# A change to a kernel

A Trainium2 kernel in raw Bass. Each change is traced through the code before it is run; then its result is given, and at the end why.

## The inputs

From the reference program:

~~~python
kernel_name = 'mk_dlrm_tower_d1_rec_r8_3c10ce'
~~~

The reference program's inputs, by name, type and shape:

~~~text
dense_ctx: float32 [2048, 16]
ids: int32 [2048, 39]
tbl_0: float32 [1000, 64]
tbl_1: float32 [12500, 64]
tbl_2: float32 [125000, 64]
tbl_3: float32 [12500, 64]
tbl_4: float32 [1000, 64]
tbl_5: float32 [1250, 64]
tbl_6: float32 [1250, 64]
tbl_7: float32 [125000, 64]
tbl_8: float32 [1250, 64]
tbl_9: float32 [12500, 64]
tbl_10: float32 [125000, 64]
tbl_11: float32 [1000, 64]
tbl_12: float32 [12500, 64]
tbl_13: float32 [12500, 64]
tbl_14: float32 [12500, 64]
tbl_15: float32 [1000, 64]
tbl_16: float32 [1250, 64]
tbl_17: float32 [1000, 64]
tbl_18: float32 [1000, 64]
tbl_19: float32 [12500, 64]
tbl_20: float32 [1000, 64]
tbl_21: float32 [1000, 64]
tbl_22: float32 [12500, 64]
tbl_23: float32 [1000, 64]
tbl_24: float32 [1000, 64]
tbl_25: float32 [1250, 64]
tbl_26: float32 [1000, 64]
tbl_27: float32 [1250, 64]
tbl_28: float32 [1000, 64]
tbl_29: float32 [1250, 64]
tbl_30: float32 [1000, 64]
tbl_31: float32 [1000, 64]
tbl_32: float32 [1000, 64]
tbl_33: float32 [1000, 64]
tbl_34: float32 [1250, 64]
tbl_35: float32 [1000, 64]
tbl_36: float32 [1000, 64]
tbl_37: float32 [1000, 64]
tbl_38: float32 [1000, 64]
W_top1: float32 [757, 512]
b_top1: float32 [512]
W_top2: float32 [512, 256]
b_top2: float32 [256]
W_top3: float32 [256, 1]
~~~

## The kernel

This version passes the check below. Parts that the changes do not touch are left out, as marked.

~~~python
import concourse.bass as bass
from concourse import mybir
from contextlib import ExitStack
VOCABS = [1000, 12500, 125000, 12500, 1000, 1250, 1250, 125000, 1250, 12500, 125000, 1000, 12500,
          12500, 12500, 1000, 1250, 1000, 1000, 12500, 1000, 1000, 12500, 1000, 1000, 1250, 1000,
          1250, 1000, 1250, 1000, 1000, 1000, 1000, 1250, 1000, 1000, 1000, 1000]
BATCH = 2048
DIM = 64
P = 128
NF = len(VOCABS)
NPAIR = NF * (NF - 1) // 2
NDENSE = 16
H1, H2 = 512, 256
R = 32
KINDS = [dict(vocab=1000, q=32, fpg=4), dict(vocab=1250, q=40, fpg=3)]
A_FIELDS = [f for f, v in enumerate(VOCABS) if v == 1000]
B_FIELDS = [f for f, v in enumerate(VOCABS) if v == 1250]
SMALL = A_FIELDS + B_FIELDS
NS = len(SMALL)
GROUPS = []
for fields, kind in ((A_FIELDS, KINDS[0]), (B_FIELDS, KINDS[1])):
    for first in range(0, len(fields), kind["fpg"]):
# ... lines 23 to 25 left out
NG = len(GROUPS)
NGA = sum(g[0] == 32 for g in GROUPS)
MEDIUM = [f for f, v in enumerate(VOCABS) if v == 12500]
MR, MQ = 100, 125
NM = 1
MPITCH = 128
DENSE_MEDIUM = MEDIUM[:NM]
GATHERED = MEDIUM[NM:] + [f for f, v in enumerate(VOCABS) if v == 125000]
NGAT = len(GATHERED)
ORDER = SMALL + DENSE_MEDIUM + GATHERED
NL = NS + NM
POS = {f: i for i, f in enumerate(ORDER)}
TILES = BATCH // P
CHUNK = 256
TPC = CHUNK // P
CHUNKS = BATCH // CHUNK
SLOTS = 2
RING = 4
KC = (NPAIR + NDENSE + P - 1) // P
LAST_PAIRS = NPAIR - (KC - 1) * P
LAST_K = LAST_PAIRS + NDENSE
PARTS = 3
QK = 64 + NS
SK = PARTS * NF
ROUND = 12582912.0
NCOL = NM * MR + NG * R
def tower(nc, ids_sample, ids_field, rows_a, rows_b, medium, gathered, dense_t, w1, b1, w2, b2, w3,
          c_field, c_part, c_pow2, c_onehot, c_select, c_ident, y_out):
    fp32, bf16, fp16 = mybir.dt.float32, mybir.dt.bfloat16, mybir.dt.float16
    fp32r, i32, u32 = mybir.dt.float32r, mybir.dt.int32, mybir.dt.uint32
    ALU = mybir.AluOpType
    ACT = mybir.ActivationFunctionType
    AX = mybir.AxisListType
    ctx = ExitStack()
    with ctx:
        def sb(name, shape, dt):
            return ctx.enter_context(nc.sbuf_tensor(name, shape, dt))
        def sem(name):
            return ctx.enter_context(nc.semaphore(name))
# ... lines 65 to 73 left out
        w1_raw = stage[:, 0:KC * H1].rearrange("p (c n) -> p c n", n=H1)
# ... lines 75 to 85 left out
        bits = sb("bits", [P, NS, 5], i32)
        mbits = sb("mbits", [P, NM, 7], i32)
        index = sb("index", [P, SLOTS, TPC, NGAT], i32)
        grows = sb("grows", [P, SLOTS, TPC, NGAT, DIM], fp32)
        s_raw = sb("s_raw", [P, TPC, NF], fp32)
# ... lines 91 to 93 left out
        rowv = sb("rowv", [P, 2, CHUNK], fp32)
# ... lines 95 to 100 left out
        w2_hi = sb("w2_hi", [P, H1 // P, H2], fp32r)
        w2_lo = sb("w2_lo", [P, H1 // P, H2], fp32r)
        w3_s = sb("w3_s", [P, H2 // P], fp32)
        b1_s = sb("b1_s", [P, H1 // P], fp32)
        b2_s = sb("b2_s", [P, H2 // P], fp32)
        h1_raw = sb("h1_raw", [P, H1 // P, CHUNK], fp32)
        h1_hi = sb("h1_hi", [P, H1 // P, CHUNK], fp32r)
        h1_lo = sb("h1_lo", [P, H1 // P, CHUNK], fp32r)
        h2_s = sb("h2_s", [P, H2 // P, CHUNK], fp32)
        y_s = sb("y_s", [1, CHUNK], fp32)
        ps = ctx.enter_context(nc.psum_tensor("ps", [P, 8, 512], fp32))
        X = [ps[:, 3 * i:3 * i + 3, :].rearrange("p b n -> p (b n)") for i in range(2)]
        B_H1, B_ROW, B_COL, B_H2 = 3, 5, 6, 7
        B_Y = B_H1
        def h1_ps(m):
            return ps[:, B_H1 + m // 2, m % 2 * CHUNK:(m % 2 + 1) * CHUNK]
        ld_ids = sem("ld_ids")
        ld_ids_s = sem("ld_ids_s")
        ld_field = sem("ld_field")
# ... lines 120 to 122 left out
        ld_select = sem("ld_select")
        ld_ident = sem("ld_ident")
        ld_rows = [sem(f"ld_rows{g}") for g in range(NG)]
        ld_middle = [sem(f"ld_middle{i}") for i in range(2)]
        ld_small_w = sem("ld_small_w")
        ld_w = sem("ld_w")
# ... lines 129 to 140 left out
        w_lo_ready = sem("w_lo_ready")
        looked_mm = sem("looked_mm")
        bits_ready = sem("bits_ready")
        small_step = sem("small_step")
        middle_step = sem("middle_step")
        picked = sem("picked")
        index_ready = sem("index_ready")
        gathered_in = [sem(f"gathered_in{s}") for s in range(SLOTS)]
        grows_used = [sem(f"grows_used{s}") for s in range(SLOTS)]
# ... lines 150 to 154 left out
        rowv_ready = sem("rowv_ready")
# ... lines 156 to 158 left out
        h1_ready = sem("h1_ready")
        h1_hi_ready = sem("h1_hi_ready")
        h1_lo_ready = sem("h1_lo_ready")
        h2_ready = sem("h2_ready")
        h2_relu = sem("h2_relu")
        y_ready = sem("y_ready")
        y_copied = sem("y_copied")
        y_stored = sem("y_stored")
        QB = BATCH // 512
        M1, M2 = H1 // P, H2 // P
        NZ = (KC + 1) // 2
        NSW = 4
        NW = 3
        block = ctx.enter_context(nc.Block())
        @block.sync
        def _(sp):
            nc.sync.sem_inc(y_stored, 16)
            sp.dma_start(ids_f, ids_field).then_inc(ld_ids, 16)
            sp.dma_start(field_c[:, :], c_field).then_inc(ld_field, 16)
            sp.dma_start(onehot_w[:, :, :], c_onehot).then_inc(ld_onehot, 16)
            sp.dma_start(part_c[:, :], c_part).then_inc(ld_part, 16)
            half = MR // 2 * DIM
            for m in range(NM):
                for i in range(2):
                    if m:
                        sp.wait_ge(middle_used, 2 * (m - 1) + i + 1)
                    sp.dma_start(stage[0:MQ, i * half:(i + 1) * half],
                                 medium[m, :, i * half:(i + 1) * half]).then_inc(ld_middle[i], 16)
            for g, (q, n, first, used) in enumerate(GROUPS):
                if g >= RING:
                    sp.wait_ge(rows_used, g - RING + 1)
                at = (first - len(A_FIELDS)) * q
                src = rows_a[g, :, :] if g < NGA else rows_b[at:at + used, :]
                sp.dma_start(rows[0:used, g % RING, :], src).then_inc(ld_rows[g], 16)
            sp.dma_start(ident[:, :], c_ident).then_inc(ld_ident, 16)
            sp.wait_ge(middle_used, 2 * NM)
            sp.dma_start(w1_raw[:, 0:KC - 1, :],
                         w1[0:(KC - 1) * P, :].rearrange("(c p) n -> p c n", p=P)).then_inc(ld_w, 16)
            sp.dma_start(w1_raw[0:LAST_K, KC - 1, :], w1[(KC - 1) * P:NPAIR + NDENSE, :]).then_inc(ld_w, 16)
            sp.dma_start(select_w[:, :, :], c_select).then_inc(ld_select, 16)
            sp.dma_start(w2_raw, w2.rearrange("(c p) n -> p c n", p=P)).then_inc(ld_w, 16)
            sp.dma_start(z_last[LAST_PAIRS:LAST_K, :], dense_t).then_inc(ld_small_w, 16)
            sp.dma_start(b1_s[:, :], b1).then_inc(ld_small_w, 16)
            sp.dma_start(b2_s[:, :], b2).then_inc(ld_small_w, 16)
            sp.dma_start(w3_s[:, :], w3).then_inc(ld_small_w, 16)
            with nc.sync.Fori(0, CHUNKS) as c:
                sp.wait_ge(y_copied, c + 2)
                sp.dma_start(y_out[:, bass.ds(c * CHUNK, CHUNK)], y_s[:, :]).then_inc(y_stored, 16)
            sp.wait_ge(y_stored, 16 * CHUNKS + 16)
        @block.gpsimd
        def _(pool):
            pool.wait_ge(ld_ids_s, 16)
            with nc.gpsimd.Fori(0, CHUNKS // SLOTS) as it:
                for s in range(SLOTS):
                    pool.wait_ge(grows_used[s], it + 1)
                    nc.gpsimd.tensor_copy(
                        index[:, s, :, :], ids_s[:, bass.ds(it * (SLOTS * TPC) + s * TPC, TPC), NL:NF]
                    ).then_inc(index_ready, 1)
                    pool.wait_ge(index_ready, s + 1)
                    for t in range(TPC):
                        for j in range(NGAT):
                            nc.gpsimd.indirect_dma_start(
                                out=grows[:, s, t, j, :], out_offset=None, in_=gathered[j],
                                in_offset=bass.IndirectOffsetOnAxis(ap=index[:, s, t, j:j + 1].bitcast(u32), axis=0),
                            ).then_inc(gathered_in[s], 16)
                nc.gpsimd.sem_clear(index_ready)
        @block.scalar
        def _(act):
            nc.scalar.sem_inc(hot_ready, 1)
            nc.scalar.sem_inc(y_copied, 1)
            act.dma_start(ids_s[:, :, :], ids_sample).then_inc(ld_ids_s, 16)
            act.dma_start(pow2[:, :], c_pow2).then_inc(ld_pow2, 16)
            act.wait_ge(ld_part, 16)
            with nc.scalar.Fori(0, QB) as b:
                for g, (q, n, first, used) in enumerate(GROUPS):
                    act.wait_ge(bcast_ready, b * NG + g + 1)
                    nc.scalar.activation(hot[0:used, g, bass.ds(b * 512, 512)], ps[0:used, g % 7, :], ACT.Relu,
                                         bias=part_c[0:used, 10:11] if g < NGA else part_c[0:used, 11:12]
                                         ).then_inc(hot_ready, 1)
            act.wait_ge(ld_w, 16 * NW)
            nc.scalar.activation(w1_hi[:, 0:KC - 1, :], w1_raw[:, 0:KC - 1, :], ACT.Copy)
            nc.scalar.activation(w1_hi[0:LAST_K, KC - 1, :], w1_raw[0:LAST_K, KC - 1, :], ACT.Copy)
            nc.scalar.activation(w2_hi[:, :, :], w2_raw, ACT.Copy).then_inc(w_hi_ready, 1)
            act.wait_ge(ld_small_w, 16 * NSW)
            def parts_by_field(c):
                act.wait_ge(st_ready, c + 1)
                nc.scalar.activation(s_parts[:, :], ps[0:SK, B_COL, 0:CHUNK], ACT.Copy).then_inc(parts_ready, 1)
            def row_factor(c, k):
                act.wait_ge(select_ready, c * NZ + k + 1)
                if k < NZ - 1:
                    nc.scalar.activation(rowv[:, :, :], ps[:, B_ROW, :].rearrange("p (a n) -> p a n", a=2),
                                         ACT.Copy).then_inc(rowv_ready, 1)
                else:
                    nc.scalar.activation(rowv[:, 0, :], ps[:, B_ROW, 0:CHUNK], ACT.Copy)
                    nc.scalar.activation(rowv[0:LAST_PAIRS, 1, :], ps[0:LAST_PAIRS, B_ROW, CHUNK:],
                                         ACT.Copy).then_inc(rowv_ready, 1)
                act.wait_ge(z_ready, c * NZ + k + 1)
                if k < NZ - 1:
                    nc.scalar.activation(z_hi[:, 2 * k:2 * k + 2, :], z_raw[:, :, :], ACT.Copy).then_inc(z_hi_ready, 1)
                else:
                    nc.scalar.activation(z_hi[:, KC - 2, :], z_raw[:, 0, :], ACT.Copy)
                    nc.scalar.activation(z_hi[0:LAST_K, KC - 1, :], z_last[:, bass.ds(c * CHUNK, CHUNK)],
                                         ACT.Copy).then_inc(z_hi_ready, 1)
            def layers(c, last):
                row_factor(c, 1)
                row_factor(c, 2)
                for pair in range(M1 // 2):
                    act.wait_ge(h1_ready, c * (M1 // 2) + pair + 1)
                    for m in (2 * pair, 2 * pair + 1):
                        nc.scalar.activation(h1_raw[:, m, :], h1_ps(m), ACT.Relu, bias=b1_s[:, m:m + 1])
                        ins = nc.scalar.activation(h1_hi[:, m, :], h1_ps(m), ACT.Relu, bias=b1_s[:, m:m + 1])
                    ins.then_inc(h1_hi_ready, 1)
                if not last:
                    parts_by_field(c + 1)
                    row_factor(c + 1, 0)
                act.wait_ge(h2_ready, c + 1)
                for m in range(M2):
                    nc.scalar.activation(h2_s[:, m, :], ps[:, B_H2, m * CHUNK:(m + 1) * CHUNK], ACT.Relu,
                                         bias=b2_s[:, m:m + 1]).then_inc(h2_relu, 1)
                act.wait_ge(y_ready, c + 1)
                act.wait_ge(y_stored, (c + 1) * 16)
                nc.scalar.activation(y_s[:, :], ps[0:1, B_Y, 0:CHUNK], ACT.Copy).then_inc(y_copied, 1)
            parts_by_field(0)
            row_factor(0, 0)
            with nc.scalar.Fori(0, CHUNKS - 1) as c:
                layers(c, False)
            layers(CHUNKS - 1, True)
        @block.vector
        def _(dve):
            chain = [0]
            def link(ins):
                chain[0] += 1
                ins.then_inc(prep, 1)
                dve.wait_ge(prep, chain[0])
            nc.vector.sem_inc(mhot_ready, 1)
# ... lines 294 to 319 left out
            def sum_group(g):
                used = GROUPS[g][3]
                dve.wait_ge(ld_rows[g], 16)
                nc.vector.tensor_reduce(sums[0:used, NM * MR + g * R:NM * MR + (g + 1) * R],
                                        rows[0:used, g % RING, :].rearrange("p (r d) -> p r d", d=DIM), AX.X,
                                        ALU.add).then_inc(rows_used, 1)
            def cut_sums(g0, g1, lo, fpg, mask):
                hi = NM * MR + g1 * R
                link(nc.vector.tensor_copy(sum_parts[:, 0, lo:hi], sums[:, lo:hi]))
                link(nc.vector.tensor_tensor(rest[:, lo:hi], sums[:, lo:hi], sum_parts[:, 0, lo:hi], ALU.subtract))
                link(nc.vector.tensor_copy(sum_parts[:, 1, lo:hi], rest[:, lo:hi]))
                link(nc.vector.tensor_tensor(sum_parts[:, 2, lo:hi], rest[:, lo:hi], sum_parts[:, 1, lo:hi],
                                             ALU.subtract))
                small = sum_parts[:, :, NM * MR:].rearrange("p a (g r) -> p a g r", r=R)
                for f in range(fpg):
                    ins = nc.vector.tensor_scalar(blocks[:, :, g0:g1, f * R:(f + 1) * R], small[:, :, g0:g1, :],
                                                  part_c[:, mask + f:mask + f + 1], None, ALU.mult)
                ins.then_inc(blocks_ready, 1)
            for g in range(NGA):
                sum_group(g)
            dve.wait_ge(rows_used, NGA)
            dve.wait_ge(middle_used, 2 * NM)
# ... lines 342 to 348 left out
                sum_group(g)
            dve.wait_ge(rows_used, NG)
            cut_sums(NGA, NG, NM * MR + NGA * R, 3, 5)
            dve.wait_ge(w_hi_ready, 1)
            nc.vector.tensor_tensor(w1_lo[:, 0:KC - 1, :], w1_raw[:, 0:KC - 1, :],
                                    w1_hi[:, 0:KC - 1, :].bitcast(fp32), ALU.subtract)
            nc.vector.tensor_tensor(w1_lo[0:LAST_K, KC - 1, :], w1_raw[0:LAST_K, KC - 1, :],
                                    w1_hi[0:LAST_K, KC - 1, :].bitcast(fp32), ALU.subtract)
            nc.vector.tensor_tensor(w2_lo[:, :, :], w2_raw, w2_hi[:, :, :].bitcast(fp32),
                                    ALU.subtract).then_inc(w_lo_ready, 1)
            dve.wait_ge(ld_pow2, 16)
            def pick(c, t, x):
                tile = c * TPC + t
                x_small = x[:, 0:NS * R].rearrange("p (f r) -> p f r", r=R)
                x_mid = x[:, NS * R:NS * R + NM * MPITCH].rearrange("p (m r) -> p m r", r=MPITCH)
                nc.vector.tensor_tensor(
                    bits[:, :, :],
                    ids_s[:, bass.ds(tile, 1), 0:NS].rearrange("p t f -> p (t f)").unsqueeze(2).broadcast_to([P, NS, 5]),
                    pow2[:, 0:5].unsqueeze(1).broadcast_to([P, NS, 5]), ALU.bitwise_and).then_inc(bits_ready, 1)
                dve.wait_ge(looked_mm, tile + 1)
                nc.vector.tensor_tensor(
                    mbits[:, :, :],
                    mlow[:, bass.ds(tile, 1), :].rearrange("p t m -> p (t m)").unsqueeze(2).broadcast_to([P, NM, 7]),
                    pow2[:, :].unsqueeze(1).broadcast_to([P, NM, 7]), ALU.bitwise_and).then_inc(bits_ready, 1)
                dve.wait_ge(bits_ready, 2)
                for step in range(7):
                    k = 64 >> step
                    n = min(k, MR - k)
                    if step > 0:
                        dve.wait_ge(middle_step, step)
                    nc.vector.copy_predicated(x_mid[:, :, 0:n], mbits[:, :, 6 - step:7 - step].broadcast_to([P, NM, n]),
                                              x_mid[:, :, k:k + n]).then_inc(middle_step, 1)
                    if step < 5:
                        k = 16 >> step
                        if step > 0:
                            dve.wait_ge(small_step, step)
                        nc.vector.copy_predicated(
                            x_small[:, :, 0:k], bits[:, :, 4 - step:5 - step].broadcast_to([P, NS, k]),
                            x_small[:, :, k:2 * k]).then_inc(small_step, 1)
                dve.wait_ge(small_step, 5)
                nc.vector.tensor_copy(s_raw[:, t, 0:NS], x_small[:, :, 0])
                dve.wait_ge(middle_step, 7)
                nc.vector.tensor_copy(s_raw[:, t, NS:NL], x_mid[:, :, 0]).then_inc(picked, 1)
                for step_sem in (bits_ready, small_step, middle_step):
                    nc.vector.sem_clear(step_sem)
            def sum_gathered(s, it):
                dve.wait_ge(gathered_in[s], (it + 1) * (16 * TPC * NGAT))
                nc.vector.tensor_reduce(s_raw[:, :, NL:NF], grows[:, s, :, :, :], AX.X,
                                        ALU.add).then_inc(grows_used[s], 1)
            def cut(c, s, it):
                dve.wait_ge(picked, (c + 1) * TPC)
                dve.wait_ge(grows_used[s], it + 2)
                first, second, third = (s_cut[:, :, a, :] for a in range(PARTS))
                nc.vector.tensor_copy(first, s_raw[:, :, :]).then_inc(cut_step, 1)
                dve.wait_ge(cut_step, c * 3 + 1)
                nc.vector.tensor_tensor(s_rest[:, :, :], s_raw[:, :, :], first, ALU.subtract).then_inc(cut_step, 1)
                dve.wait_ge(cut_step, c * 3 + 2)
                nc.vector.tensor_copy(second, s_rest[:, :, :]).then_inc(cut_step, 1)
                dve.wait_ge(cut_step, c * 3 + 3)
                nc.vector.tensor_tensor(third, s_rest[:, :, :], second, ALU.subtract).then_inc(cut_ready, 1)
            def products(c, k, first=False):
                if not first:
                    dve.wait_ge(z_lo_ready, c * NZ + k)
                dve.wait_ge(rowv_ready, c * NZ + k + 1)
                if k < NZ - 1:
                    nc.vector.tensor_tensor(z_raw[:, :, :], rowv[:, :, :],
                                            ps[:, B_COL, :].rearrange("p (a n) -> p a n", a=2),
                                            ALU.mult).then_inc(z_ready, 1)
                else:
                    nc.vector.tensor_tensor(z_raw[:, 0, :], rowv[:, 0, :], ps[:, B_COL, 0:CHUNK], ALU.mult)
                    nc.vector.tensor_tensor(z_last[0:LAST_PAIRS, bass.ds(c * CHUNK, CHUNK)], rowv[0:LAST_PAIRS, 1, :],
                                            ps[0:LAST_PAIRS, B_COL, CHUNK:], ALU.mult).then_inc(z_ready, 1)
                dve.wait_ge(z_hi_ready, c * NZ + k + 1)
                if k < NZ - 1:
                    nc.vector.tensor_tensor(z_lo[:, 2 * k:2 * k + 2, :], z_raw[:, :, :],
                                            z_hi[:, 2 * k:2 * k + 2, :].bitcast(fp32),
                                            ALU.subtract).then_inc(z_lo_ready, 1)
                else:
                    nc.vector.tensor_tensor(z_lo[:, KC - 2, :], z_raw[:, 0, :], z_hi[:, KC - 2, :].bitcast(fp32),
                                            ALU.subtract)
                    nc.vector.tensor_tensor(z_lo[0:LAST_K, KC - 1, :], z_last[:, bass.ds(c * CHUNK, CHUNK)],
                                            z_hi[0:LAST_K, KC - 1, :].bitcast(fp32),
                                            ALU.subtract).then_inc(z_lo_ready, 1)
            def hidden_rest(c):
                for pair in range(M1 // 2):
                    dve.wait_ge(h1_hi_ready, c * (M1 // 2) + pair + 1)
                    both = slice(2 * pair, 2 * pair + 2)
                    nc.vector.tensor_tensor(h1_lo[:, both, :], h1_raw[:, both, :], h1_hi[:, both, :].bitcast(fp32),
                                            ALU.subtract).then_inc(h1_lo_ready, 1)
            def step(c, s_next, it_next):
                last = s_next is None
                products(c, 1)
                if not last:
                    pick(c + 1, 0, X[0])
                products(c, 2)
                if not last:
                    pick(c + 1, 1, X[0])
                    sum_gathered(s_next, it_next)
                    cut(c + 1, s_next, it_next)
                hidden_rest(c)
                if not last:
                    products(c + 1, 0)
            sum_gathered(0, 0)
            pick(0, 0, X[0])
            pick(0, 1, X[1])
            cut(0, 0, 0)
            dve.wait_ge(ld_small_w, 16 * NSW)
            products(0, 0, first=True)
            with nc.vector.Fori(0, CHUNKS // SLOTS - 1) as it:
                for s in range(SLOTS):
                    step(it * SLOTS + s, (s + 1) % SLOTS, it + (s + 1) // SLOTS)
            step(CHUNKS - 2, SLOTS - 1, CHUNKS // SLOTS - 1)
            step(CHUNKS - 1, None, None)
        @block.tensor
        def _(pe):
            pe.wait_ge(ld_onehot, 16)
            pe.wait_ge(quot_ready, 1)
            with nc.tensor.Fori(0, QB) as b:
                for g, (q, n, first, used) in enumerate(GROUPS):
                    if g == 0:
                        pe.wait_ge(hot_ready, b * NG + 1)
                    elif g >= 7:
                        pe.wait_ge(hot_ready, b * NG + g - 5)
                    nc.tensor.matmul(ps[0:used, g % 7, :], onehot_w[:, g, 0:used], quot[:, bass.ds(b * 512, 512)],
                                     start=True, stop=True).then_inc(bcast_ready, 1)
            with nc.tensor.Fori(0, QB) as b:
                for m in range(NM):
# ... lines 476 to 480 left out
            def look_up_groups(c, t, x, g0, g1):
                at = (c * TPC + t) * P
                for g in range(g0, g1):
                    q, n, first, used = GROUPS[g]
                    for a in range(PARTS):
                        ins = nc.tensor.matmul(x[:, first * R:(first + n) * R], hot[0:used, g, bass.ds(at, P)],
                                               blocks[0:used, a, g, 0:n * R], start=a == 0, stop=a == PARTS - 1)
                return ins
            def look_up_middle(c, t, x):
                at = (c * TPC + t) * P
                for m in range(NM):
                    for a in range(PARTS):
                        nc.tensor.matmul(x[:, NS * R + m * MPITCH:NS * R + m * MPITCH + MR],
                                         hot[0:MQ, NG + m, bass.ds(at, P)],
                                         sum_parts[0:MQ, a, m * MR:(m + 1) * MR], start=a == 0, stop=a == PARTS - 1)
            def look_up(c, t):
                look_up_middle(c, t, X[0])
                look_up_groups(c, t, X[0], 0, NG).then_inc(looked_mm, 1)
            def transpose_sums(c):
                pe.wait_ge(cut_ready, c + 1)
                for t in range(TPC):
                    ins = nc.tensor.matmul(ps[0:SK, B_COL, t * P:(t + 1) * P],
                                           s_cut[:, t, :, :].rearrange("p a f -> p (a f)"), ident[:, :],
                                           start=True, stop=True)
                ins.then_inc(st_ready, 1)
            def select(c, k):
                if k == 0:
                    pe.wait_ge(parts_ready, c + 1)
                else:
                    pe.wait_ge(z_ready, c * NZ + k)
                for side, bank in ((0, B_ROW), (1, B_COL)):
                    for a in range(2):
                        kc = 2 * k + a
                        m = P if kc < KC - 1 else LAST_PAIRS
                        ins = nc.tensor.matmul(ps[0:m, bank, a * CHUNK:(a + 1) * CHUNK],
                                               select_w[:, side, kc * P:kc * P + m], s_parts[:, :],
                                               start=True, stop=True)
                ins.then_inc(select_ready, 1)
            def layer1(c, k):
                if k == 0:
                    pe.wait_ge(y_copied, c + 1)
                pe.wait_ge(z_lo_ready, c * NZ + k + 1)
                for kc in (2 * k, 2 * k + 1):
                    n = P if kc < KC - 1 else LAST_K
                    for m in range(M1):
                        to = slice(m * P, (m + 1) * P)
                        for i, (w, v) in enumerate(((w1_hi, z_hi), (w1_hi, z_lo), (w1_lo, z_hi))):
                            ins = nc.tensor.matmul(h1_ps(m), w[0:n, kc, to], v[0:n, kc, :],
                                                   start=kc == 0 and m % 2 == 0 and i == 0,
                                                   stop=kc == KC - 1 and i == 2, skip_group_check=True)
                        if kc == KC - 1 and m % 2:
                            ins.then_inc(h1_ready, 1)
            def layer2(c):
                for m in range(M2):
                    to = slice(m * P, (m + 1) * P)
                    for k in range(M1):
                        if m == 0 and k % 2 == 0:
                            pe.wait_ge(h1_lo_ready, c * (M1 // 2) + k // 2 + 1)
                        for i, (w, v) in enumerate(((w2_hi, h1_hi), (w2_hi, h1_lo), (w2_lo, h1_hi))):
                            ins = nc.tensor.matmul(ps[:, B_H2, m * CHUNK:(m + 1) * CHUNK], w[:, k, to], v[:, k, :],
                                                   start=k == 0 and i == 0, stop=k == M1 - 1 and i == 2)
                ins.then_inc(h2_ready, 1)
            def layer3(c):
                for k in range(M2):
                    pe.wait_ge(h2_relu, c * M2 + k + 1)
                    ins = nc.tensor.matmul(ps[0:1, B_Y, 0:CHUNK], w3_s[:, k:k + 1], h2_s[:, k, :],
                                           start=k == 0, stop=k == M2 - 1)
                ins.then_inc(y_ready, 1)
            def step(c, last):
                select(c, 1)
                if not last:
                    look_up(c + 1, 0)
                layer1(c, 0)
                if not last:
                    pe.wait_ge(picked, (c + 1) * TPC + 1)
                    look_up(c + 1, 1)
                select(c, 2)
                layer1(c, 1)
                layer1(c, 2)
                if not last:
                    transpose_sums(c + 1)
                    select(c + 1, 0)
                layer2(c)
                layer3(c)
            pe.wait_ge(blocks_ready, 1)
            for t in range(TPC):
                look_up_middle(0, t, X[t])
                look_up_groups(0, t, X[t], 0, NGA)
            pe.wait_ge(blocks_ready, 2)
            for t in range(TPC):
                look_up_groups(0, t, X[t], NGA, NG).then_inc(looked_mm, 1)
            pe.wait_ge(ld_ident, 16)
            transpose_sums(0)
            pe.wait_ge(ld_select, 16)
            select(0, 0)
            pe.wait_ge(w_lo_ready, 1)
            with nc.tensor.Fori(0, CHUNKS - 1) as c:
                step(c, False)
            step(CHUNKS - 1, True)
def kernel(**inputs):
    import numpy as np
    import ml_dtypes
# ... lines 583 to 585 left out
    arrays = {}
# ... lines 587 to 589 left out
    def filled(f, rows):
        table = np.asarray(inputs[f"tbl_{f}"])
        return np.concatenate([table, table[:rows - table.shape[0]]]).reshape(-1, R * DIM)
    arrays["rows_a"] = np.concatenate([filled(f, 32 * R) for f in A_FIELDS]).reshape(NGA, P, R * DIM)
    arrays["rows_b"] = np.concatenate([filled(f, 40 * R) for f in B_FIELDS])
    arrays["medium"] = np.stack([np.asarray(inputs[f"tbl_{f}"]).reshape(MQ, MR * DIM) for f in DENSE_MEDIUM])
    for j, f in enumerate(GATHERED):
        arrays[f"gathered_{j}"] = np.asarray(inputs[f"tbl_{f}"])
    arrays["dense_t"] = np.ascontiguousarray(np.asarray(inputs["dense_ctx"]).T)
    arrays["w1"] = np.asarray(inputs["W_top1"])
    arrays["b1"] = np.ascontiguousarray(np.asarray(inputs["b_top1"]).reshape(H1 // P, P).T)
    arrays["w2"] = np.asarray(inputs["W_top2"])
    arrays["b2"] = np.ascontiguousarray(np.asarray(inputs["b_top2"]).reshape(H2 // P, P).T)
    arrays["w3"] = np.ascontiguousarray(np.asarray(inputs["W_top3"]).reshape(H2 // P, P).T)
# ... lines 604 to 615 left out
    c_pow2 = np.tile(2 ** np.arange(7, dtype=np.int32), (P, 1)).astype(np.int32)
    c_onehot = np.zeros((QK, NG + NM, P), np.float16)
    for g, (q, n, first, used) in enumerate(GROUPS):
# ... lines 619 to 633 left out
    ap = {n: nc.dram_tensor(n, a.shape, mybir.dt.from_np(a.dtype), kind="ExternalInput").ap() for n, a in arrays.items()}
    y = nc.dram_tensor("y_out", (1, BATCH), mybir.dt.float32, kind="ExternalOutput").ap()
    tower(nc, ap["ids_sample"], ap["ids_field"], ap["rows_a"], ap["rows_b"], ap["medium"],
          [ap[f"gathered_{j}"] for j in range(NGAT)], ap["dense_t"], ap["w1"], ap["b1"], ap["w2"], ap["b2"],
          ap["w3"], ap["c_field"], ap["c_part"], ap["c_pow2"], ap["c_onehot"], ap["c_select"], ap["c_ident"], y)
    r = run_bass_kernel_spmd(nc, [arrays], core_ids=[0])
    return r.results[0]["y_out"].reshape(BATCH, 1)
~~~

## The check

Each version is built for the chip and then run in the instruction-level simulator with its race detector on. The run must end, and the outputs must be finite and agree with the reference within bounds. A version can fail by a data race, a semaphore race, a deadlock, NaN or inf, wrong values, a read of memory that it has not written, or a refusal by the build. The simulator fills memory that was never written with NaN and refuses most reads of bytes that still belong to an earlier tile.

## Change 1, to the kernel above

~~~diff
--- before.py
+++ after.py
@@ -43,13 +43,13 @@
 RING = 4
 KC = (NPAIR + NDENSE + P - 1) // P
 LAST_PAIRS = NPAIR - (KC - 1) * P
-LAST_K = LAST_PAIRS + NDENSE
+LAST_K = LAST_PAIRS + NDENSE + 1
 PARTS = 3
 QK = 64 + NS
 SK = PARTS * NF
 ROUND = 12582912.0
 NCOL = NM * MR + NG * R
-def tower(nc, ids_sample, ids_field, rows_a, rows_b, medium, gathered, dense_t, w1, b1, w2, b2, w3,
+def tower(nc, ids_sample, ids_field, rows_a, rows_b, medium, gathered, dense_t, w1, w2, b2, w3,
           c_field, c_part, c_pow2, c_onehot, c_select, c_ident, y_out):
     fp32, bf16, fp16 = mybir.dt.float32, mybir.dt.bfloat16, mybir.dt.float16
     fp32r, i32, u32 = mybir.dt.float32r, mybir.dt.int32, mybir.dt.uint32
@@ -101,9 +101,7 @@
         w2_hi = sb("w2_hi", [P, H1 // P, H2], fp32r)
         w2_lo = sb("w2_lo", [P, H1 // P, H2], fp32r)
         w3_s = sb("w3_s", [P, H2 // P], fp32)
-        b1_s = sb("b1_s", [P, H1 // P], fp32)
         b2_s = sb("b2_s", [P, H2 // P], fp32)
-        h1_raw = sb("h1_raw", [P, H1 // P, CHUNK], fp32)
         h1_hi = sb("h1_hi", [P, H1 // P, CHUNK], fp32r)
         h1_lo = sb("h1_lo", [P, H1 // P, CHUNK], fp32r)
         h2_s = sb("h2_s", [P, H2 // P, CHUNK], fp32)
@@ -111,9 +109,9 @@
         ps = ctx.enter_context(nc.psum_tensor("ps", [P, 8, 512], fp32))
         X = [ps[:, 3 * i:3 * i + 3, :].rearrange("p b n -> p (b n)") for i in range(2)]
         B_H1, B_ROW, B_COL, B_H2 = 3, 5, 6, 7
-        B_Y = B_H1
-        def h1_ps(m):
-            return ps[:, B_H1 + m // 2, m % 2 * CHUNK:(m % 2 + 1) * CHUNK]
+        B_Y = B_H2
+        def halves(bank):
+            return ps[:, bank, :].rearrange("p (a n) -> p a n", a=2)
         ld_ids = sem("ld_ids")
         ld_ids_s = sem("ld_ids_s")
         ld_field = sem("ld_field")
@@ -167,7 +165,7 @@
         QB = BATCH // 512
         M1, M2 = H1 // P, H2 // P
         NZ = (KC + 1) // 2
-        NSW = 4
+        NSW = 3
         NW = 3
         block = ctx.enter_context(nc.Block())
         @block.sync
@@ -194,11 +192,10 @@
             sp.wait_ge(middle_used, 2 * NM)
             sp.dma_start(w1_raw[:, 0:KC - 1, :],
                          w1[0:(KC - 1) * P, :].rearrange("(c p) n -> p c n", p=P)).then_inc(ld_w, 16)
-            sp.dma_start(w1_raw[0:LAST_K, KC - 1, :], w1[(KC - 1) * P:NPAIR + NDENSE, :]).then_inc(ld_w, 16)
+            sp.dma_start(w1_raw[0:LAST_K, KC - 1, :], w1[(KC - 1) * P:(KC - 1) * P + LAST_K, :]).then_inc(ld_w, 16)
             sp.dma_start(select_w[:, :, :], c_select).then_inc(ld_select, 16)
             sp.dma_start(w2_raw, w2.rearrange("(c p) n -> p c n", p=P)).then_inc(ld_w, 16)
             sp.dma_start(z_last[LAST_PAIRS:LAST_K, :], dense_t).then_inc(ld_small_w, 16)
-            sp.dma_start(b1_s[:, :], b1).then_inc(ld_small_w, 16)
             sp.dma_start(b2_s[:, :], b2).then_inc(ld_small_w, 16)
             sp.dma_start(w3_s[:, :], w3).then_inc(ld_small_w, 16)
             with nc.sync.Fori(0, CHUNKS) as c:
@@ -246,12 +243,12 @@
             def row_factor(c, k):
                 act.wait_ge(select_ready, c * NZ + k + 1)
                 if k < NZ - 1:
-                    nc.scalar.activation(rowv[:, :, :], ps[:, B_ROW, :].rearrange("p (a n) -> p a n", a=2),
-                                         ACT.Copy).then_inc(rowv_ready, 1)
+                    nc.scalar.activation(rowv[:, :, :], halves(B_ROW), ACT.Copy).then_inc(rowv_ready, 1)
                 else:
                     nc.scalar.activation(rowv[:, 0, :], ps[:, B_ROW, 0:CHUNK], ACT.Copy)
                     nc.scalar.activation(rowv[0:LAST_PAIRS, 1, :], ps[0:LAST_PAIRS, B_ROW, CHUNK:],
                                          ACT.Copy).then_inc(rowv_ready, 1)
+            def round_products(c, k):
                 act.wait_ge(z_ready, c * NZ + k + 1)
                 if k < NZ - 1:
                     nc.scalar.activation(z_hi[:, 2 * k:2 * k + 2, :], z_raw[:, :, :], ACT.Copy).then_inc(z_hi_ready, 1)
@@ -259,30 +256,40 @@
                     nc.scalar.activation(z_hi[:, KC - 2, :], z_raw[:, 0, :], ACT.Copy)
                     nc.scalar.activation(z_hi[0:LAST_K, KC - 1, :], z_last[:, bass.ds(c * CHUNK, CHUNK)],
                                          ACT.Copy).then_inc(z_hi_ready, 1)
-            def layers(c, last):
-                row_factor(c, 1)
-                row_factor(c, 2)
+            def hidden1(c):
                 for pair in range(M1 // 2):
                     act.wait_ge(h1_ready, c * (M1 // 2) + pair + 1)
-                    for m in (2 * pair, 2 * pair + 1):
-                        nc.scalar.activation(h1_raw[:, m, :], h1_ps(m), ACT.Relu, bias=b1_s[:, m:m + 1])
-                        ins = nc.scalar.activation(h1_hi[:, m, :], h1_ps(m), ACT.Relu, bias=b1_s[:, m:m + 1])
-                    ins.then_inc(h1_hi_ready, 1)
-                if not last:
-                    parts_by_field(c + 1)
-                    row_factor(c + 1, 0)
+                    nc.scalar.activation(h1_hi[:, 2 * pair:2 * pair + 2, :], halves(B_H1 + pair),
+                                         ACT.Relu).then_inc(h1_hi_ready, 1)
+            def hidden2(c):
                 act.wait_ge(h2_ready, c + 1)
                 for m in range(M2):
                     nc.scalar.activation(h2_s[:, m, :], ps[:, B_H2, m * CHUNK:(m + 1) * CHUNK], ACT.Relu,
                                          bias=b2_s[:, m:m + 1]).then_inc(h2_relu, 1)
+            def result(c):
                 act.wait_ge(y_ready, c + 1)
                 act.wait_ge(y_stored, (c + 1) * 16)
                 nc.scalar.activation(y_s[:, :], ps[0:1, B_Y, 0:CHUNK], ACT.Copy).then_inc(y_copied, 1)
-            parts_by_field(0)
-            row_factor(0, 0)
-            with nc.scalar.Fori(0, CHUNKS - 1) as c:
-                layers(c, False)
-            layers(CHUNKS - 1, True)
+            def step(c, first):
+                if not first:
+                    hidden1(c - 1)
+                parts_by_field(c)
+                row_factor(c, 0)
+                round_products(c, 0)
+                row_factor(c, 1)
+                if not first:
+                    hidden2(c - 1)
+                round_products(c, 1)
+                if not first:
+                    result(c - 1)
+                row_factor(c, 2)
+                round_products(c, 2)
+            step(0, True)
+            with nc.scalar.Fori(1, CHUNKS) as c:
+                step(c, False)
+            hidden1(CHUNKS - 1)
+            hidden2(CHUNKS - 1)
+            result(CHUNKS - 1)
         @block.vector
         def _(dve):
             chain = [0]
@@ -335,6 +342,10 @@
                     ins = nc.vector.tensor_scalar(blocks[:, :, g0:g1, f * R:(f + 1) * R], small[:, :, g0:g1, :],
                                                   part_c[:, mask + f:mask + f + 1], None, ALU.mult)
                 ins.then_inc(blocks_ready, 1)
+            def sum_gathered(s, it):
+                dve.wait_ge(gathered_in[s], (it + 1) * (16 * TPC * NGAT))
+                nc.vector.tensor_reduce(s_raw[:, :, NL:NF], grows[:, s, :, :, :], AX.X,
+                                        ALU.add).then_inc(grows_used[s], 1)
             for g in range(NGA):
                 sum_group(g)
             dve.wait_ge(rows_used, NGA)
@@ -349,6 +360,7 @@
                 sum_group(g)
             dve.wait_ge(rows_used, NG)
             cut_sums(NGA, NG, NM * MR + NGA * R, 3, 5)
+            sum_gathered(0, 0)
             dve.wait_ge(w_hi_ready, 1)
             nc.vector.tensor_tensor(w1_lo[:, 0:KC - 1, :], w1_raw[:, 0:KC - 1, :],
                                     w1_hi[:, 0:KC - 1, :].bitcast(fp32), ALU.subtract)
@@ -357,10 +369,8 @@
             nc.vector.tensor_tensor(w2_lo[:, :, :], w2_raw, w2_hi[:, :, :].bitcast(fp32),
                                     ALU.subtract).then_inc(w_lo_ready, 1)
             dve.wait_ge(ld_pow2, 16)
-            def pick(c, t, x):
+            def pick_bits(c, t):
                 tile = c * TPC + t
-                x_small = x[:, 0:NS * R].rearrange("p (f r) -> p f r", r=R)
-                x_mid = x[:, NS * R:NS * R + NM * MPITCH].rearrange("p (m r) -> p m r", r=MPITCH)
                 nc.vector.tensor_tensor(
                     bits[:, :, :],
                     ids_s[:, bass.ds(tile, 1), 0:NS].rearrange("p t f -> p (t f)").unsqueeze(2).broadcast_to([P, NS, 5]),
@@ -370,31 +380,34 @@
                     mbits[:, :, :],
                     mlow[:, bass.ds(tile, 1), :].rearrange("p t m -> p (t m)").unsqueeze(2).broadcast_to([P, NM, 7]),
                     pow2[:, :].unsqueeze(1).broadcast_to([P, NM, 7]), ALU.bitwise_and).then_inc(bits_ready, 1)
-                dve.wait_ge(bits_ready, 2)
-                for step in range(7):
-                    k = 64 >> step
+            def pick_levels(x, lo, hi):
+                x_small = x[:, 0:NS * R].rearrange("p (f r) -> p f r", r=R)
+                x_mid = x[:, NS * R:NS * R + NM * MPITCH].rearrange("p (m r) -> p m r", r=MPITCH)
+                for level in range(lo, hi):
+                    if level == 0:
+                        dve.wait_ge(bits_ready, 2)
+                    else:
+                        dve.wait_ge(middle_step, level)
+                    k = 64 >> level
                     n = min(k, MR - k)
-                    if step > 0:
-                        dve.wait_ge(middle_step, step)
-                    nc.vector.copy_predicated(x_mid[:, :, 0:n], mbits[:, :, 6 - step:7 - step].broadcast_to([P, NM, n]),
+                    nc.vector.copy_predicated(x_mid[:, :, 0:n], mbits[:, :, 6 - level:7 - level].broadcast_to([P, NM, n]),
                                               x_mid[:, :, k:k + n]).then_inc(middle_step, 1)
-                    if step < 5:
-                        k = 16 >> step
-                        if step > 0:
-                            dve.wait_ge(small_step, step)
+                    if level < 5:
+                        if level > 0:
+                            dve.wait_ge(small_step, level)
+                        k = 16 >> level
                         nc.vector.copy_predicated(
-                            x_small[:, :, 0:k], bits[:, :, 4 - step:5 - step].broadcast_to([P, NS, k]),
+                            x_small[:, :, 0:k], bits[:, :, 4 - level:5 - level].broadcast_to([P, NS, k]),
                             x_small[:, :, k:2 * k]).then_inc(small_step, 1)
+            def pick_out(t, x):
+                x_small = x[:, 0:NS * R].rearrange("p (f r) -> p f r", r=R)
+                x_mid = x[:, NS * R:NS * R + NM * MPITCH].rearrange("p (m r) -> p m r", r=MPITCH)
                 dve.wait_ge(small_step, 5)
                 nc.vector.tensor_copy(s_raw[:, t, 0:NS], x_small[:, :, 0])
                 dve.wait_ge(middle_step, 7)
                 nc.vector.tensor_copy(s_raw[:, t, NS:NL], x_mid[:, :, 0]).then_inc(picked, 1)
                 for step_sem in (bits_ready, small_step, middle_step):
                     nc.vector.sem_clear(step_sem)
-            def sum_gathered(s, it):
-                dve.wait_ge(gathered_in[s], (it + 1) * (16 * TPC * NGAT))
-                nc.vector.tensor_reduce(s_raw[:, :, NL:NF], grows[:, s, :, :, :], AX.X,
-                                        ALU.add).then_inc(grows_used[s], 1)
             def cut(c, s, it):
                 dve.wait_ge(picked, (c + 1) * TPC)
                 dve.wait_ge(grows_used[s], it + 2)
@@ -418,6 +431,7 @@
                     nc.vector.tensor_tensor(z_raw[:, 0, :], rowv[:, 0, :], ps[:, B_COL, 0:CHUNK], ALU.mult)
                     nc.vector.tensor_tensor(z_last[0:LAST_PAIRS, bass.ds(c * CHUNK, CHUNK)], rowv[0:LAST_PAIRS, 1, :],
                                             ps[0:LAST_PAIRS, B_COL, CHUNK:], ALU.mult).then_inc(z_ready, 1)
+            def products_rest(c, k):
                 dve.wait_ge(z_hi_ready, c * NZ + k + 1)
                 if k < NZ - 1:
                     nc.vector.tensor_tensor(z_lo[:, 2 * k:2 * k + 2, :], z_raw[:, :, :],
@@ -433,31 +447,47 @@
                 for pair in range(M1 // 2):
                     dve.wait_ge(h1_hi_ready, c * (M1 // 2) + pair + 1)
                     both = slice(2 * pair, 2 * pair + 2)
-                    nc.vector.tensor_tensor(h1_lo[:, both, :], h1_raw[:, both, :], h1_hi[:, both, :].bitcast(fp32),
-                                            ALU.subtract).then_inc(h1_lo_ready, 1)
-            def step(c, s_next, it_next):
+                    nc.vector.scalar_tensor_tensor(out=h1_lo[:, both, :], in0=halves(B_H1 + pair), scalar=0.0,
+                                                   in1=h1_hi[:, both, :].bitcast(fp32), op0=ALU.max,
+                                                   op1=ALU.subtract).then_inc(h1_lo_ready, 1)
+            def step(c, s_next, it_next, first=False):
                 last = s_next is None
+                if not first:
+                    hidden_rest(c - 1)
+                if not last:
+                    pick_bits(c + 1, 0)
+                    pick_levels(X[0], 0, 1)
+                products(c, 0, first)
+                if not last:
+                    pick_levels(X[0], 1, 3)
+                products_rest(c, 0)
+                if not last:
+                    pick_levels(X[0], 3, 7)
+                    pick_out(0, X[0])
                 products(c, 1)
-                if not last:
-                    pick(c + 1, 0, X[0])
+                products_rest(c, 1)
+                if not last:
+                    pick_bits(c + 1, 1)
+                    pick_levels(X[0], 0, 1)
                 products(c, 2)
                 if not last:
-                    pick(c + 1, 1, X[0])
+                    pick_levels(X[0], 1, 3)
+                products_rest(c, 2)
+                if not last:
+                    pick_levels(X[0], 3, 7)
+                    pick_out(1, X[0])
                     sum_gathered(s_next, it_next)
                     cut(c + 1, s_next, it_next)
-                hidden_rest(c)
-                if not last:
-                    products(c + 1, 0)
-            sum_gathered(0, 0)
-            pick(0, 0, X[0])
-            pick(0, 1, X[1])
+            for t in range(TPC):
+                pick_bits(0, t)
+                pick_levels(X[t], 0, 7)
+                pick_out(t, X[t])
             cut(0, 0, 0)
             dve.wait_ge(ld_small_w, 16 * NSW)
-            products(0, 0, first=True)
+            step(0, 1, 0, first=True)
             with nc.vector.Fori(0, CHUNKS // SLOTS - 1) as it:
-                for s in range(SLOTS):
-                    step(it * SLOTS + s, (s + 1) % SLOTS, it + (s + 1) // SLOTS)
-            step(CHUNKS - 2, SLOTS - 1, CHUNKS // SLOTS - 1)
+                step(it * SLOTS + 1, 0, it + 1)
+                step(it * SLOTS + 2, 1, it + 1)
             step(CHUNKS - 1, None, None)
         @block.tensor
         def _(pe):
@@ -517,51 +547,59 @@
                                                start=True, stop=True)
                 ins.then_inc(select_ready, 1)
             def layer1(c, k):
-                if k == 0:
-                    pe.wait_ge(y_copied, c + 1)
                 pe.wait_ge(z_lo_ready, c * NZ + k + 1)
-                for kc in (2 * k, 2 * k + 1):
-                    n = P if kc < KC - 1 else LAST_K
-                    for m in range(M1):
-                        to = slice(m * P, (m + 1) * P)
+                for m in range(M1):
+                    to = slice(m * P, (m + 1) * P)
+                    for kc in (2 * k, 2 * k + 1):
+                        n = P if kc < KC - 1 else LAST_K
                         for i, (w, v) in enumerate(((w1_hi, z_hi), (w1_hi, z_lo), (w1_lo, z_hi))):
-                            ins = nc.tensor.matmul(h1_ps(m), w[0:n, kc, to], v[0:n, kc, :],
+                            ins = nc.tensor.matmul(ps[:, B_H1 + m // 2, m % 2 * CHUNK:(m % 2 + 1) * CHUNK],
+                                                   w[0:n, kc, to], v[0:n, kc, :],
                                                    start=kc == 0 and m % 2 == 0 and i == 0,
                                                    stop=kc == KC - 1 and i == 2, skip_group_check=True)
-                        if kc == KC - 1 and m % 2:
-                            ins.then_inc(h1_ready, 1)
+                    if k == NZ - 1 and m % 2:
+                        ins.then_inc(h1_ready, 1)
             def layer2(c):
-                for m in range(M2):
-                    to = slice(m * P, (m + 1) * P)
-                    for k in range(M1):
-                        if m == 0 and k % 2 == 0:
-                            pe.wait_ge(h1_lo_ready, c * (M1 // 2) + k // 2 + 1)
+                pe.wait_ge(y_copied, c + 1)
+                for k in range(M1):
+                    if k % 2 == 0:
+                        pe.wait_ge(h1_lo_ready, c * (M1 // 2) + k // 2 + 1)
+                    for m in range(M2):
+                        to = slice(m * P, (m + 1) * P)
                         for i, (w, v) in enumerate(((w2_hi, h1_hi), (w2_hi, h1_lo), (w2_lo, h1_hi))):
                             ins = nc.tensor.matmul(ps[:, B_H2, m * CHUNK:(m + 1) * CHUNK], w[:, k, to], v[:, k, :],
-                                                   start=k == 0 and i == 0, stop=k == M1 - 1 and i == 2)
+                                                   start=k == 0 and m == 0 and i == 0, stop=k == M1 - 1 and i == 2,
+                                                   skip_group_check=True)
                 ins.then_inc(h2_ready, 1)
             def layer3(c):
+                pe.wait_ge(h2_relu, c * M2 + M2)
                 for k in range(M2):
-                    pe.wait_ge(h2_relu, c * M2 + k + 1)
                     ins = nc.tensor.matmul(ps[0:1, B_Y, 0:CHUNK], w3_s[:, k:k + 1], h2_s[:, k, :],
                                            start=k == 0, stop=k == M2 - 1)
                 ins.then_inc(y_ready, 1)
-            def step(c, last):
+            def step(c, first, last):
+                if first:
+                    pe.wait_ge(ld_ident, 16)
+                transpose_sums(c)
+                if not last:
+                    look_up(c + 1, 0)
+                if first:
+                    pe.wait_ge(ld_select, 16)
+                select(c, 0)
+                if not first:
+                    layer2(c - 1)
                 select(c, 1)
-                if not last:
-                    look_up(c + 1, 0)
+                if first:
+                    pe.wait_ge(w_lo_ready, 1)
                 layer1(c, 0)
+                if not first:
+                    layer3(c - 1)
+                select(c, 2)
                 if not last:
                     pe.wait_ge(picked, (c + 1) * TPC + 1)
                     look_up(c + 1, 1)
-                select(c, 2)
                 layer1(c, 1)
                 layer1(c, 2)
-                if not last:
-                    transpose_sums(c + 1)
-                    select(c + 1, 0)
-                layer2(c)
-                layer3(c)
             pe.wait_ge(blocks_ready, 1)
             for t in range(TPC):
                 look_up_middle(0, t, X[t])
@@ -569,14 +607,12 @@
             pe.wait_ge(blocks_ready, 2)
             for t in range(TPC):
                 look_up_groups(0, t, X[t], NGA, NG).then_inc(looked_mm, 1)
-            pe.wait_ge(ld_ident, 16)
-            transpose_sums(0)
-            pe.wait_ge(ld_select, 16)
-            select(0, 0)
-            pe.wait_ge(w_lo_ready, 1)
-            with nc.tensor.Fori(0, CHUNKS - 1) as c:
-                step(c, False)
-            step(CHUNKS - 1, True)
+            step(0, True, False)
+            with nc.tensor.Fori(1, CHUNKS - 1) as c:
+                step(c, False, False)
+            step(CHUNKS - 1, False, True)
+            layer2(CHUNKS - 1)
+            layer3(CHUNKS - 1)
 def kernel(**inputs):
     import numpy as np
     import ml_dtypes
@@ -595,9 +631,8 @@
     arrays["medium"] = np.stack([np.asarray(inputs[f"tbl_{f}"]).reshape(MQ, MR * DIM) for f in DENSE_MEDIUM])
     for j, f in enumerate(GATHERED):
         arrays[f"gathered_{j}"] = np.asarray(inputs[f"tbl_{f}"])
-    arrays["dense_t"] = np.ascontiguousarray(np.asarray(inputs["dense_ctx"]).T)
-    arrays["w1"] = np.asarray(inputs["W_top1"])
-    arrays["b1"] = np.ascontiguousarray(np.asarray(inputs["b_top1"]).reshape(H1 // P, P).T)
+    arrays["dense_t"] = np.concatenate([np.asarray(inputs["dense_ctx"]).T, np.ones((1, BATCH), f32)])
+    arrays["w1"] = np.concatenate([np.asarray(inputs["W_top1"]), np.asarray(inputs["b_top1"]).reshape(1, H1)])
     arrays["w2"] = np.asarray(inputs["W_top2"])
     arrays["b2"] = np.ascontiguousarray(np.asarray(inputs["b_top2"]).reshape(H2 // P, P).T)
     arrays["w3"] = np.ascontiguousarray(np.asarray(inputs["W_top3"]).reshape(H2 // P, P).T)
@@ -634,7 +669,7 @@
     ap = {n: nc.dram_tensor(n, a.shape, mybir.dt.from_np(a.dtype), kind="ExternalInput").ap() for n, a in arrays.items()}
     y = nc.dram_tensor("y_out", (1, BATCH), mybir.dt.float32, kind="ExternalOutput").ap()
     tower(nc, ap["ids_sample"], ap["ids_field"], ap["rows_a"], ap["rows_b"], ap["medium"],
-          [ap[f"gathered_{j}"] for j in range(NGAT)], ap["dense_t"], ap["w1"], ap["b1"], ap["w2"], ap["b2"],
+          [ap[f"gathered_{j}"] for j in range(NGAT)], ap["dense_t"], ap["w1"], ap["w2"], ap["b2"],
           ap["w3"], ap["c_field"], ap["c_part"], ap["c_pow2"], ap["c_onehot"], ap["c_select"], ap["c_ident"], y)
     r = run_bass_kernel_spmd(nc, [arrays], core_ids=[0])
     return r.results[0]["y_out"].reshape(BATCH, 1)
~~~

### Trace

1. Hunks in order.
- `LAST_K` gains 1; `b1` leaves `tower`; `b1_s` and `h1_raw` go.
- `B_Y` moves from bank 3 to bank 7 (`B_H2`); `halves(bank)` gives [P, 2, 256].
- `NSW` 4 to 3; the `b1` DMA goes; the `w1` tail and `dense_t` grow by a row.
- ACT: `row_factor` splits off `round_products`; `hidden1`, `hidden2`, `result` run one chunk late; loop is `Fori(1, CHUNKS)`.
- DVE: `sum_gathered(0, 0)` moves up; `pick` splits into `pick_bits`, `pick_levels`, `pick_out`; `products` splits; `hidden_rest` reads PSUM by `scalar_tensor_tensor`, one chunk late.
- PE: `layer1` puts m outside kc; `layer2` puts k outside m with one start; `layer3` waits for both `h2_relu`; `layer2/3` run one chunk late.
- Host: a ones row on `dense_t`, `b_top1` appended to `w1`.

2. Shapes. There are 20 fields of 1000, 8 of 1250, 8 of 12500, 3 of 125000: NS=28, NG=8, NGAT=10. NPAIR=741, KC=6, LAST_PAIRS=101, LAST_K=118. `w1` has 758 rows; 640+118=758. `dense_t` has 17 rows for `z_last[101:118]`. KC comes from 757, and 758 still fits 768. `z_last[:, ...]` feeds `z_hi[0:LAST_K]`; its declaration is left out but must follow `LAST_K` for the old code to agree. The ones row times the bias row adds b1 once. `f32` on the host is defined, if at all, in left-out lines; nothing is settled there.

3. Is `ld_small_w` still right? Three DMAs (dense, b2, w3) give 48; ACT and DVE wait 16*3=48. Agrees.

4. PSUM map: X spans 28*32+128=1024 columns, so X[0] touches banks 0-1 and X[1] banks 3-4. Row is 5, column 6, h2 and y share 7.

5. Accumulation bits in `layer1`. Bank 3: m=0, kc=0, i=0 starts and clears the whole bank; m=1, kc=0 then finds its columns clear and overwrites. Later kc add. Bank 4 repeats with m=2, 3. `h1_ready` rises at k=2 for m=1 and m=3, two per chunk, after both halves. The Trainium skill states that matmuls complete in program order, so the last one covers m=0.
In `layer2`, k=0, m=0, i=0 clears bank 7; m=1 overwrites, the rest add. Sound under the skill's zero-region rule.

6. Does y overwrite unread h2? `layer3(c)` waits `h2_relu` at 2c+2, after both ACT reads. Does the next `layer2` overwrite unread y? `layer2(c)` waits `y_copied` c+1: seed 1 plus results 0..c-1. For c=0 the seed alone passes; for c=7 it needs 8. Closed.

7. Bank 3/4 reuse: could `layer1(c, 0)` overwrite what DVE still reads through `halves(B_H1 + pair)`? PE runs `layer2(c-1)` before it, which waits `h1_lo_ready` at 2(c-1)+2, incremented by those reads; ACT's reads precede by `h1_hi_ready`. For c=0, the X[1] picks precede `cut_ready` 1, which `transpose_sums(0)` awaited. While PE fills bank 4, ACT may read only bank 3; DVE reads a bank only after ACT finishes it. No shared bank at one time.

8. The new DVE operand: one PSUM tensor, `h1_hi` in SBUF, immediate 0.0, out fp32r in SBUF. The skill's limit of one PSUM tensor input holds. max(p,0) minus rounded relu(p) is the same remainder as before. ACT's new Relu without bias takes a PSUM source and SBUF output of equal [P,2,256] shapes.

9. `h1_hi` and `h1_lo` reuse: `hidden1(c-1)` waits `h1_ready` from `layer1(c-1, 2)`, issued after `layer2(c-2)` in PE's step c-1. Matmul order closes it. `h2_s`: `hidden2(c-1)` follows `result(c-2)`, which awaited `y_ready` c-1.

10. Banks 5 and 6. `select(c, 1)` waits `z_ready` 3c+1, from `products(c, 0)`, itself behind `rowv_ready` 3c+1; both readers are done. `select(c, 2)` waits 3c+2. `transpose_sums(c)` follows `layer1(c-1, 2)`, which awaited `z_lo_ready` 3c, past `products(c-1, 2)`. `select(c, 0)` waits `parts_ready`. For `rowv`, each `row_factor` follows the previous `round_products` and its `z_ready`. `s_parts(c)` is rewritten after ACT saw `select_ready` 3c. All closed.

11. `z_raw`: `products(c, k)` waits `z_lo_ready` 3c+k, and `products_rest` awaited `z_hi_ready`. `z_hi` columns 0-1: `round_products(c, 0)` depends through `z_ready` and `rowv_ready` on `select(c, 0)`, which PE issues after `layer1(c-1, 2)`. Closed.

12. The split pick. `looked_mm` starts at 2; `look_up(c+1, 0)` makes it 2c+3, the value `pick_bits(c+1, 0)` awaits (tile 2c+2). `look_up(c+1, 1)` waits `picked` 2c+3, which is 2 from chunk 0 plus 2 per later chunk plus one. Levels 0, 1-2, 3-6 await `middle_step` 1..6 and `small_step` 1..4; `pick_out` awaits 7 and 5 before clearing, with `bits_ready` 2 consumed at level 0. No increment is outstanding at the clear. `look_up(c+1, 0)` rewrites X[0] after `cut_ready` c+1, hence after `picked` 2c+2.

13. `s_cut`: `cut(c+1)` follows `looked_mm` 2c+3, issued after `transpose_sums(c)`. `s_raw` is rewritten after the `cut_step` 3c+3 wait, past both reads. Slots: step 0 takes chunk 1 slot 1; loop trips give c=1..6 with slots 0,1 and it+1; step 7 takes none. `cut` waits `grows_used[s]` it+2, which needs a seed of 1 from left-out lines, as before.

14. Does the early `sum_gathered(0, 0)` block a cycle? It waits 320 from Pool gathers, which need ids and that seed, nothing later on DVE. `blocks_ready` 2 was already issued.

15. Deadlock at a middle trip, c=3. PE: T(3), look-up, select 0, `layer2(2)` needs DVE's first item `hidden_rest(2)`, needing ACT's first item `hidden1(2)`, needing `layer1(2, 2)`. ACT then gets parts, row 0, round 0, row 1, `hidden2(2)` after `layer2(2)`. `layer1(3, 0)`, `layer3(2)`, `select(3, 2)` need `z_lo` 10, `h2_relu` 6, `z_ready` 11; DVE supplies the last before its wait for `look_up(4, 1)`. ACT `round_products(3, 1)` precedes `result(2)`. No cycle. First trip: the `w_lo_ready` wait follows `select(0, 1)`, and DVE sets it before any pick. End: `layer2(7)`, `layer3(7)` meet ACT's tail; DVE `step(CHUNKS - 1)` does `hidden_rest(6)` and no call gives `hidden_rest(7)`?

16. Testing that question. DVE's printed calls end with `step(CHUNKS - 1, None, None)`. Within that hunk the following context is `@block.tensor`, directly after it. The DVE step has `hidden_rest(c - 1)` under `if not first` only; the tail of `step` is under `if not last` and ends with `cut`. So `hidden_rest` runs for chunks 0..6: `h1_lo_ready` ends at 14. PE's final `layer2(CHUNKS - 1)` waits 7*2+0+1=15. No other instruction increments `h1_lo_ready`.

17. Consequence: PE stops at that wait, `h2_ready` stays 7, ACT's `hidden2(7)` waits for 8, and `y_copied` stops at 8 while SP's last trip awaits 9. This is certain on every schedule. The earlier steps found no race or bad value preceding it; the forecast is a hang in the last chunk.

Verdict before the run: it deadlocks (chance of passing: 4 in 100).

### Result

The version deadlocked.

~~~text
DeadlockException: Deadlock detected!
simulate(): machine quiescent with 42 timeline(s) still parked — deadlock:
  core 0 I-1736: parked on SemWait { wait: SyncWait { sync_type: semaphore, id: 154, ant_name: Some("h1_lo_ready"), wait_mode: sem_ge_imm, wait_value: Some(15), wait_reg: None }, receive_overhead_ns: 29 }
  core 0 I-1754: parked on Dev
~~~

## Trying a fix

Steps 15 to 17 found this fault. The message's parked wait, `h1_lo_ready` at 15, is the 7*2+0+1 of `layer2(CHUNKS - 1)`, one above the 14 that step 16 counted. The repair has to supply `hidden_rest(CHUNKS - 1)` after the last DVE `step`. The message is cut after that line.

~~~diff
--- before.py
+++ after.py
@@ -490,4 +490,5 @@
                 step(it * SLOTS + 2, 1, it + 1)
             step(CHUNKS - 1, None, None)
+            hidden_rest(CHUNKS - 1)
         @block.tensor
         def _(pe):
~~~

The added call waits `h1_hi_ready` at 15 and 16, which ACT's `hidden1(CHUNKS - 1)` supplies, and raises `h1_lo_ready` to 16, so the final `layer2` passes both waits. `h1_lo` was last read by `layer2(6)`, before `layer1(7, 2)` raised `h1_ready`. The remaining risk is a race or wrong value in the last chunk that the hang hid, or a left-out line that disagrees. Chance of passing: 85 in 100.

The patched version passed the check.

The run ended with no race reported and outputs within bounds, so the last chunk drains on every engine in the simulator; a chip was not tried. The patch cures the fault: it supplies the missing subtraction itself, so `h1_lo` holds chunk 7's remainders before `layer2(CHUNKS - 1)` reads them. It gives up no overlap and no part of the change. ACT and PE already have their tails, and no other place needs mending.

## Why change 1 failed

A wait for a count can end only if the increments that run bring the semaphore to that count; order cannot make up for a missing call. Before the change, `step` on the Vector engine called `hidden_rest(c)` for its own chunk, the last one included: eight calls of two increments each, 16 in all. A chip would hang too: the Trainium skill (Debugging Trainium Hangs) lists unsatisfiable semaphore waits as a cause.

The trace in hindsight. Step 16 decided it, and step 17's values 7, 8 and 9 recount correctly.

The patched version's pass agrees, in the simulator, with what steps 5 to 14 closed: shared bank 7, the delayed PSUM reads, the split pick and the `scalar_tensor_tensor` operands. Steps 2, 13 and 14 rested partly on left-out lines: the `z_last` declaration, `f32`, and the `grows_used` seed. The pass is consistent with all three.

To carry over. When a change delays a stage by one iteration or more, count the stage's calls on every engine that takes part, and check that each engine still makes, in its loop or after it, every call that its consumers' waits need.
